# A change to a kernel

A Trainium2 kernel in Tile for eight cores. Each change is traced through the code before it is run; then its result is given, and at the end why.

## The kernel

This version passes the check below.

~~~python
import ml_dtypes
import numpy as np
import concourse.bass as bass
from concourse import mybir
from concourse.masks import make_identity
F32 = mybir.dt.float32
BF = mybir.dt.bfloat16
F16 = mybir.dt.float16
A = mybir.AluOpType
AF = mybir.ActivationFunctionType
X = mybir.AxisListType.X
EPS = 1e-5
LN_SHIFT = 56
def input_shard_spec():
    return {
        "x": (("core_a", "core_b"), None, None),
        "ctx_1024": (("core_a", "core_b"), None, None),
        "L0_ffn_w12": (("core_a", "core_b", "hbm"), None, None),
        "L0_ffn_w3": (("core_a", "core_b", "hbm"), None, None),
    }
def kernel(tc, ins, outs):
    nc = tc.nc
    ET = mybir.EngineType
    with tc.sbuf_pool(name="sb", bufs=1) as sb, tc.psum_pool(name="ps", bufs=1) as pp:
        with tc.manual_schedule(engines={ET.PE, ET.Activation, ET.DVE}):
            every = body(tc, nc, ins, sb, pp)
        nc.sync.dma_start(
            out=outs[0].rearrange("b (p h) f -> p b (h f)", h=2), in_=every[:].rearrange("p (b h) f -> p b (h f)", h=2)
        )
def body(tc, nc, ins, sb, pp):
    V, S, G, T = nc.vector, nc.scalar, nc.gpsimd, nc.tensor
    col = lambda n: ins[n][:].rearrange("(p o) -> p o", o=1)
    row = lambda n: ins[n][:].rearrange("(o f) -> o f", o=1)
    t_ = lambda n, shape, dt=BF: sb.tile(shape, dt, name=n)
    bank = lambda b, n, shape, dt=F32: pp.tile(shape, dt, name=n, tag=f"b{b}")
    def load(eng, n, shape, src):
        t = t_(n, shape)
        eng.dma_start(out=t[:], in_=src)
        return t
    def mm(o, l, r, start=False, stop=False):
        T.matmul(o, l, r, start=start, stop=stop)
    pid = nc.vector.partition_id()
    half = nc.vector.snap(pid % 2)
    xt = load(nc.sync, "xt", [128, 2, 128], ins["x"][0].rearrange("(p h) d -> p h d", h=2))
    cx = load(S, "cx", [128, 2, 128], ins["ctx_1024"][0].rearrange("(p h) d -> p h d", h=2))
    wk = load(nc.sync, "wk", [128, 128], ins["L0_xattn_wk"][:, :])
    pb = load(S, "pb", [128, 2, 256], ins["L0_xattn_pos_bias"].rearrange("(p h) j -> p h j", h=2))
    S.preload_act_table_set("natural_log_exp_and_others")
    bq = load(nc.sync, "bq", [128, 1], col("L0_xattn_bq"))
    wq = load(nc.sync, "wq", [128, 128], ins["L0_xattn_wq"][:, :])
    wv = load(nc.sync, "wv", [128, 128], ins["L0_xattn_wv"][:, :])
    wo = load(nc.sync, "wo", [128, 128], ins["L0_xattn_wo"][:, :])
    w12 = load(nc.sync, "w12", [128, 2, 2, 128], ins["L0_ffn_w12"][0].rearrange("(c p t) d -> p c t d", c=2, t=2))
    w3 = load(nc.sync, "w3", [128, 128, 2], ins["L0_ffn_w3"][0].rearrange("d (p t) -> d p t", t=2))
    w1 = load(nc.sync, "w1", [128, 128, 4], ins["L0_xattn_w1"].rearrange("d (p t) -> d p t", t=4))
    w2 = load(nc.sync, "w2", [128, 4, 128], ins["L0_xattn_w2"].rearrange("(p t) d -> p t d", t=4))
    gw = load(nc.sync, "gw", [8, 128], ins["L0_ffn_gate_w"][:, :])
    cst = t_("cst", [128, 1], F32)
    V.memset(cst[:], EPS)
    eps = cst[:, 0:1]
    ones = t_("ones", [128, 128])
    V.memset(ones[:], 1.0)
    onesm = t_("onesm", [128, 128])
    V.memset(onesm[:], 1.0 / 128)
    def const_pair(v):
        hi = float(np.float32(np.array(v, ml_dtypes.bfloat16)))
        return hi, v - hi
    def mean_tile(n, v):
        t = t_(n, [128, 128])
        hi, lo = const_pair(2 * v)
        V.memset(t[0:64, :], hi)
        V.memset(t[64:128, :], lo)
        return t
    E1 = mean_tile("E1", EPS)
    E2 = mean_tile("E2", EPS * EPS)
    em = t_("em", [128, 2, 128])
    for i, v in enumerate(const_pair(EPS / 128)):
        V.memset(em[:, i, :], v)
    idn = t_("idn", [128, 128])
    make_identity(nc, idn[:])
    M2 = t_("M2", [128, 257])
    G.memset(M2[:], -1.0)
    G.affine_select(out=M2[:], in_=M2[:], compare_op=A.is_ge, fill=0.0, base=1 + 31, pattern=[[-1, 257]], channel_multiplier=2)
    G.affine_select(out=M2[:], in_=M2[:], compare_op=A.is_ge, fill=0.0, base=31 - 1, pattern=[[1, 257]], channel_multiplier=-2)
    bv = load(G, "bv", [1, 128], row("L0_xattn_bv"))
    gg = t_("gg", [128, 2])
    G.dma_start(out=gg[:, 0:1], in_=ins["g_xattn"][:].partition_broadcast(128))
    G.dma_start(out=gg[:, 1:2], in_=ins["g_ffn"][:].partition_broadcast(128))
    gamma = load(G, "gamma", [128, 1], col("L0_xattn_gamma"))
    beta = load(G, "beta", [128, 1], col("L0_xattn_beta"))
    bo = load(G, "bo", [128, 1], col("L0_xattn_bo"))
    b1 = load(G, "b1", [1, 512], row("L0_xattn_b1"))
    b2 = load(G, "b2", [128, 1], col("L0_xattn_b2"))
    st = t_("st", [128, 2, 6], F32)
    mv = t_("mv", [128, 2, 2], F32)
    for i in range(2):
        V.bn_stats(st[:, i, :], xt[:, i, :])
    for i in range(2):
        V.bn_aggr(mv[:, i, :], st[:, i, :])
    lnv = t_("lnv", [128, 2], F32)
    rstd = t_("rstd", [128, 2], F32)
    S.activation(lnv[:], mv[:, :, 1], AF.Ln, bias=eps)
    S.activation(rstd[:], lnv[:], AF.Exp, scale=-0.5)
    xc = t_("xc", [128, 2, 128])
    for i in range(2):
        V.tensor_scalar(xc[:, i, :], xt[:, i, :], mv[:, i, 0:1], None, A.subtract)
    embp = [bank(i, f"embp{i}", [128, 128]) for i in range(2)]
    dg = t_("dg", [128, 2, 128], F16)
    embT = t_("embT", [128, 256])
    for i in range(2):
        mm(embp[i][:], cx[:, i, :], idn[:], start=True)
    for i in range(2):
        V.tensor_scalar(dg[:, i, :], idn[:], rstd[:, i : i + 1], None, A.mult)
        mm(embp[i][:], xc[:, i, :], dg[:, i, :], stop=True)
        S.copy(embT[:, 128 * i : 128 * i + 128], embp[i][:])
    w = t_("w", [128, 256])
    V.tensor_tensor(w[:], pb[:].rearrange("p h j -> p (h j)")[:, bass.ds(half * 256, 256)], M2[:, bass.ds(1 - half, 256)], A.mult)
    nmw = t_("nmw", [128, 1], F32)
    V.tensor_reduce(nmw[:], w[:], axis=X, op=A.min)
    ew = t_("ew", [128, 128, 2])
    S.activation(ew[:].rearrange("p a b -> p (a b)"), w[:], AF.Exp, bias=nmw[:], scale=-1.0)
    embO = t_("embO", [128, 128])
    V.tensor_copy(embO[:], embT[:, bass.ds(half * 128, 128)])
    kTp = bank(2, "kTp", [128, 256])
    mm(kTp[:], wk[:], embT[:], start=True, stop=True)
    kp = [bank(b, f"kp{b}", [128, 128]) for b in (3, 1)]
    for i in range(2):
        mm(kp[i][:], embT[:, 128 * i : 128 * i + 128], wk[:], start=True)
    qp = bank(0, "qp", [128, 128])
    mm(qp[:], wq[:], embO[:], start=True, stop=True)
    C = t_("C", [128, 128])
    G.tensor_tensor(C[:], idn[:], onesm[:], A.subtract)
    mk = t_("mk", [128, 1], F32)
    V.reduce_max(mk[:], kTp[:], axis=X)
    nbq = t_("nbq", [128, 1], F32)
    G.tensor_scalar(nbq[:], bq[:], -1.0, None, A.mult)
    eq = t_("eq", [128, 128], F32)
    S.activation(eq[:], qp[:], AF.Exp, scale=-1.0, bias=nbq[:])
    ewp = bank(5, "ewp", [128, 2, 128], BF)
    for i in range(2):
        T.transpose(ewp[:, i, :], ew[:, :, i], idn[:])
    dmk = t_("dmk", [128, 128])
    V.tensor_scalar(dmk[:], idn[:], mk[:], -1.0, A.mult, A.mult)
    V.tensor_scalar(eq[:], eq[:], 1.0, 2.0**-LN_SHIFT, A.add, A.mult)
    ewT = t_("ewT", [128, 2, 128])
    S.copy(ewT[:], ewp[:])
    vp = bank(4, "vp", [128, 2, 128])
    for i in range(2):
        mm(vp[:, i, :], ones[0:1, :], bv[:], start=True)
        mm(vp[:, i, :], embT[:, 128 * i : 128 * i + 128], wv[:], stop=True)
    for i in range(2):
        mm(kp[i][:], ones[:], dmk[:], stop=True)
    ek = t_("ek", [128, 2, 128])
    vb = t_("vb", [128, 2, 128])
    S.activation(ek[:, 0, :], kp[0][:], AF.Exp)
    S.activation(ek[:, 1, :], kp[1][:], AF.Exp)
    S.copy(vb[:], vp[:])
    sig = t_("sig", [128, 128], F32)
    V.reciprocal(sig[:], eq[:])
    ekv = t_("ekv", [128, 2, 128])
    denp = bank(0, "denp", [128, 128])
    nump = bank(2, "nump", [128, 128])
    wtp = bank(6, "wtp", [128, 6, 128], BF)
    for i in range(4):
        T.transpose(wtp[:, i, :], w12[:, i // 2, i % 2, :], idn[:])
    for i in range(2):
        mm(denp[:], ek[:, i, :], ewT[:, i, :], start=i == 0, stop=i == 1)
    for i in range(2):
        V.tensor_tensor(ekv[:, i, :], ek[:, i, :], vb[:, i, :], A.mult)
        mm(nump[:], ekv[:, i, :], ewT[:, i, :], start=i == 0, stop=i == 1)
    lnd = t_("lnd", [128, 128], F32)
    S.activation(lnd[:], denp[:], AF.Ln, scale=2.0**LN_SHIFT)
    rden = t_("rden", [128, 128])
    S.activation(rden[:], lnd[:], AF.Exp, scale=-1.0)
    wos = t_("wos", [128, 1], F32)
    V.reduce_sum(wos[:], wo[:], axis=X)
    ns = t_("ns", [128, 128])
    V.tensor_tensor(ns[:], sig[:], nump[:], A.mult)
    yT = t_("yT", [128, 128])
    V.tensor_tensor(yT[:], ns[:], rden[:], A.mult)
    G.tensor_scalar(wos[:], wos[:], 1.0 / 128, None, A.mult)
    woc = t_("woc", [128, 128])
    G.tensor_scalar(woc[:], wo[:], wos[:], None, A.subtract)
    gam = t_("gam", [128, 1], F32)
    G.tensor_copy(gam[:], gamma[:])
    tg = t_("tg", [128, 2], F32)
    S.activation(tg[:], gg[:], AF.Exp, scale=2.0)
    G.tensor_scalar(tg[:], tg[:], 1.0, None, A.add)
    V.reciprocal(tg[:], tg[:])
    G.tensor_scalar(tg[:], tg[:], -2.0, 1.0, A.mult, A.add)
    w2s = t_("w2s", [128, 4], F32)
    V.reduce_sum(w2s[:], w2[:], axis=X)
    G.tensor_scalar(w2s[:], w2s[:], 1.0 / 128, None, A.mult)
    w2c = t_("w2c", [128, 4, 128])
    for i in range(2):
        G.tensor_scalar(w2c[:, i, :], w2[:, i, :], w2s[:, i : i + 1], None, A.subtract)
    bb = t_("bb", [128, 1])
    G.tensor_tensor(bb[:], beta[:], b2[:], A.add)
    tgg = t_("tgg", [128, 1], F32)
    G.tensor_tensor(tgg[:], tg[:, 0:1], gam[:], A.mult)
    bet = t_("bet", [128, 1], F32)
    G.tensor_copy(bet[:], beta[:])
    tgb = t_("tgb", [128, 1])
    G.tensor_tensor(tgb[:], tg[:, 0:1], bet[:], A.mult)
    tgbB = tgb[:, 0:1].to_broadcast([128, 128])
    dgt = t_("dgt", [128, 128], F16)
    G.tensor_scalar(dgt[:], idn[:], tgg[:], None, A.mult)
    Cg = t_("Cg", [128, 128], F16)
    G.tensor_scalar(Cg[:], C[:], tgg[:], None, A.mult)
    for i in range(2):
        T.transpose(wtp[:, 4 + i, :], w3[:, :, i], idn[:])
    xTp = bank(7, "xTp", [128, 256], BF)
    for i in range(2):
        T.transpose(xTp[:, 128 * i : 128 * i + 128], xt[:, i, :], idn[:])
    z1a = bank(1, "z1a", [128, 128])
    z1b = bank(3, "z1b", [128, 128])
    for z in (z1a, z1b):
        mm(z[:], C[:], embO[:], start=True)
        mm(z[:], C[:], bo[:, 0:1].to_broadcast([128, 128]))
    cp = bank(5, "cp", [1, 512])
    mm(cp[:], beta[:], w1[:].rearrange("d p t -> d (p t)"), start=True)
    mm(z1a[:], woc[:], yT[:], stop=True)
    mm(z1b[:], woc[:], yT[:], stop=True)
    mm(cp[:], ones[0:1, 0:1], b1[:], stop=True)
    wTo = t_("wTo", [128, 768])
    S.copy(wTo[:, 0:512], wtp[:, 0:4, :].rearrange("p a b -> p (a b)"))
    sq1 = t_("sq1", [128, 128])
    S.activation(sq1[:], z1a[:], AF.Square)
    S.copy(wTo[:, 512:768], wtp[:, 4:6, :].rearrange("p a b -> p (a b)"))
    xTo = t_("xTo", [128, 128])
    V.tensor_copy(xTo[:], xTp[:, bass.ds(half * 128, 128)])
    z1g = t_("z1g", [128, 128])
    V.tensor_scalar(z1g[:], z1b[:], gam[:], None, A.mult)
    v1p = bank(4, "v1p", [128, 128])
    mm(v1p[:], onesm[:], E1[:], start=True)
    mm(v1p[:], onesm[:], sq1[:], stop=True)
    ln1 = t_("ln1", [128, 128], F32)
    S.activation(ln1[:], v1p[:], AF.Ln)
    std = t_("std", [128, 128])
    S.activation(std[:], ln1[:], AF.Exp, scale=0.5)
    crow = t_("crow", [1, 128, 4])
    V.tensor_copy(crow[:].rearrange("o p t -> o (p t)"), cp[:])
    for i in range(2, 4):
        V.tensor_scalar(w2c[:, i, :], w2[:, i, :], w2s[:, i : i + 1], None, A.subtract)
    up = bank(6, "up", [128, 128])
    hp = [bank(b, f"hp{b}", [128, 128]) for b in (0, 2, 5, 7)]
    for i in range(4):
        mm(hp[i][:], w1[:, :, i], z1g[:], start=True)
    mm(up[:], C[:], z1g[:], start=True)
    v2p = bank(1, "v2p", [128, 128])
    mm(v2p[:], onesm[:], E2[:], start=True)
    for i in range(2):
        mm(v2p[:], em[:, i, :], sq1[:])
    hr = t_("hr", [128, 4, 128])
    for i in range(4):
        mm(hp[i][:], crow[:, :, i], std[0:1, :], stop=True)
        if i % 2 == 0:
            S.activation(hr[:, i, :], hp[i][:], AF.Relu)
        else:
            V.tensor_scalar(hr[:, i, :], hp[i][:], 0.0, None, A.max)
    r2p = bank(3, "r2p", [1, 128])
    mm(r2p[:], bb[:], C[:], start=True, stop=True)
    r2 = t_("r2", [1, 128])
    S.copy(r2[:], r2p[:])
    for i in range(4):
        mm(up[:], w2c[:, i, :], hr[:, i, :])
    mm(up[:], r2[:], std[0:1, :], stop=True)
    squ = t_("squ", [128, 128])
    S.activation(squ[:], up[:], AF.Square)
    gwp = bank(0, "gwp", [128, 8])
    mm(gwp[:], gw[:], idn[0:8, 0:8], start=True, stop=True)
    gwT = t_("gwT", [128, 8])
    V.tensor_copy(gwT[:], gwp[:])
    gcp = bank(2, "gcp", [128, 8])
    mm(gcp[:], C[:], gwT[:], start=True, stop=True)
    gc = t_("gc", [128, 2, 8], F32)
    V.tensor_copy(gc[:, 0, :], gcp[:])
    V.tensor_scalar(gc[:, 1, :], gcp[:], tgg[:], None, A.mult)
    ghi = t_("ghi", [128, 2, 8])
    V.tensor_copy(ghi[:], gc[:])
    glo = t_("glo", [128, 2, 8])
    V.tensor_tensor(glo[:], gc[:], ghi[:], A.subtract)
    mm(v2p[:], onesm[:], squ[:], stop=True)
    ln2 = t_("ln2", [128, 128], F32)
    S.activation(ln2[:], v2p[:], AF.Ln)
    rs2 = t_("rs2", [128, 128], F32)
    S.activation(rs2[:], ln2[:], AF.Exp, scale=-0.5)
    uh = t_("uh", [128, 128], F16)
    V.tensor_tensor(uh[:], up[:], rs2[:], A.mult)
    x2t = bank(3, "x2t", [128, 128])
    mm(x2t[:], xTo[:], idn[:], start=True)
    mm(x2t[:], tgbB, idn[:])
    x2p = bank(4, "x2p", [128, 128])
    mm(x2p[:], C[:], xTo[:], start=True)
    mm(x2p[:], C[:], tgbB)
    scp = bank(5, "scp", [128, 8])
    for i, g in enumerate((ghi, glo)):
        mm(scp[:], xTo[:], g[:, 0, :], start=i == 0)
        mm(scp[:], tgbB, g[:, 0, :])
    mm(x2t[:], uh[:], dgt[:], stop=True)
    for i, g in enumerate((ghi, glo)):
        mm(scp[:], uh[:], g[:, 1, :], stop=i == 1)
    mm(x2p[:], Cg[:], uh[:], stop=True)
    st4 = t_("st4", [128, 6], F32)
    V.bn_stats(st4[:], x2t[:])
    m8 = t_("m8", [128, 8], F32)
    V.max(m8[:], scp[:])
    mv4 = t_("mv4", [128, 2], F32)
    V.bn_aggr(mv4[:], st4[:])
    nd = t_("nd", [128, 1], F32)
    V.tensor_scalar(nd[:], m8[:, 1:2], m8[:, 0:1], None, A.subtract)
    x2c = t_("x2c", [128, 128], F32)
    S.copy(x2c[:], x2p[:])
    ln4 = t_("ln4", [128, 1], F32)
    S.activation(ln4[:], mv4[:, 1:2], AF.Ln, bias=eps)
    rs4b = t_("rs4b", [128, 1])
    S.activation(rs4b[:], ln4[:], AF.Exp, scale=-0.5)
    rs4 = t_("rs4", [128, 1], F32)
    S.activation(rs4[:], ln4[:], AF.Exp, scale=-0.5)
    op = bank(3, "op", [128, 128])
    mm(op[:], xTo[:], idn[:], start=True)
    mm(op[:], tgbB, idn[:])
    mm(op[:], uh[:], dgt[:])
    rbp = bank(7, "rbp", [128, 128])
    mm(rbp[:], rs4b[:, 0:1].to_broadcast([128, 128]), idn[:], start=True, stop=True)
    ee = t_("ee", [128, 1], F32)
    S.activation(ee[:], nd[:], AF.Exp, scale=rs4[:])
    S.preload_act_table(AF.Silu)
    K1 = t_("K1", [128, 8], F32)
    V.tensor_scalar(K1[:], scp[:], m8[:, 1:2], tg[:, 1:2], A.is_ge, A.mult)
    K2 = t_("K2", [128, 8], F32)
    V.tensor_scalar(K2[:], scp[:], m8[:, 0:1], tg[:, 1:2], A.is_ge, A.mult)
    P2 = t_("P2", [128, 8], F32)
    V.tensor_tensor(P2[:], K1[:], K2[:], A.subtract)
    Q2 = t_("Q2", [128, 8], F32)
    V.tensor_tensor(Q2[:], K2[:], P2[:], A.subtract)
    hT = t_("hT", [128, 128], F16)
    V.tensor_tensor(hT[:], x2c[:], rbp[:], A.mult)
    p1 = t_("p1", [128, 1], F32)
    V.tensor_scalar(p1[:], ee[:], 1.0, None, A.add)
    V.reciprocal(p1[:], p1[:])
    prob = t_("prob", [128, 8])
    V.scalar_tensor_tensor(prob[:], Q2[:], p1[:], P2[:], A.mult, A.add)
    wT = t_("wT", [128, 8, 768])
    with tc.collective(replica_groups=[list(range(8))], shared_outs=[wT[:]], sems=1) as cc:
        (recv,) = cc.sems
        inc = cc.remote_dma_broadcast_einops(wT[:], wTo[:], remote_sem=recv, repeat="R p f -> S p R f")
        cc.wait_inc(recv, inc, acquire=[wT[:]])
    h1 = [bank(b, f"h1p{b}", [128, 4, 128]) for b in (0, 1, 2, 6)]
    def h1_group(g):
        for j in range(4):
            mm(h1[g][:, j, :], wT[:, 2 * g + j // 2, 128 * (j % 2) : 128 * (j % 2) + 128], hT[:], start=True, stop=True)
    h1_group(0)
    rhs2 = []
    for q in range(2):
        pbc = bank(4 + q, f"pbc{q}", [128, 4, 128])
        for e in range(4):
            mm(pbc[:, e, :], prob[:, 4 * q + e : 4 * q + e + 1].to_broadcast([128, 128]), idn[:], start=True, stop=True)
        r = t_(f"rhs2{q}", [128, 4, 128], F16)
        V.tensor_tensor(r[:], hT[:].unsqueeze(1).to_broadcast([128, 4, 128]), pbc[:], A.mult)
        rhs2.append(r)
    h1_group(1)
    h1_group(2)
    h1_group(3)
    hid = []
    def w3_group(g):
        for j in range(4):
            e = 2 * g + j // 2
            mm(op[:], hid[g][:, j, :], wT[:, e, 512 + 128 * (j % 2) : 640 + 128 * (j % 2)], stop=g == 3 and j == 3)
    for g in range(4):
        sl = t_(f"sl{g}", [128, 4, 128])
        S.activation(sl[:], h1[g][:], AF.Silu)
        h2 = bank((7, 4, 5, 0)[g], f"h2p{g}", [128, 4, 128])
        for j in range(4):
            e = 2 * g + j // 2
            mm(h2[:, j, :], wT[:, e, 256 + 128 * (j % 2) : 384 + 128 * (j % 2)], rhs2[e // 4][:, e % 4, :], start=True, stop=True)
        hd = t_(f"hid{g}", [128, 4, 128])
        V.tensor_tensor(hd[:], sl[:], h2[:], A.mult)
        hid.append(hd)
        if g > 0:
            w3_group(g - 1)
    w3_group(3)
    mine = t_("mine", [128, 128])
    V.tensor_copy(mine[:], op[:])
    every = t_("every", [128, 8, 128])
    with tc.collective(replica_groups=[list(range(8))], shared_outs=[every[:]], sems=1) as cc:
        (recv,) = cc.sems
        inc = cc.remote_dma_broadcast_einops(every[:], mine[:], remote_sem=recv, repeat="R p f -> S p R f")
        cc.wait_inc(recv, inc, acquire=[every[:]])
    return every
~~~

## The check

Each version is built for the chip and then run in the instruction-level simulator with its race detector on. The run must end, and the outputs must be finite and agree with the reference within bounds. A version can fail by a data race, a semaphore race, a deadlock, NaN or inf, wrong values, a read of memory that it has not written, or a refusal by the build. The simulator fills memory that was never written with NaN and refuses most reads of bytes that still belong to an earlier tile. Tile gives a tile its slot at its first write; tiles of one tag take their slots in the order in which the code first writes them, while other ready work may be reordered; a deadlock over slots is found when the kernel is built.

## Change 1, to the kernel above

~~~diff
--- before.py
+++ after.py
@@ -10,6 +10,7 @@
 AF = mybir.ActivationFunctionType
 X = mybir.AxisListType.X
 EPS = 1e-5
+W = (4, 6, 4, 2, 0, 4, 4)
 LN_SHIFT = 56
 def input_shard_spec():
     return {
@@ -39,29 +40,6 @@
         return t
     def mm(o, l, r, start=False, stop=False):
         T.matmul(o, l, r, start=start, stop=stop)
-    pid = nc.vector.partition_id()
-    half = nc.vector.snap(pid % 2)
-    xt = load(nc.sync, "xt", [128, 2, 128], ins["x"][0].rearrange("(p h) d -> p h d", h=2))
-    cx = load(S, "cx", [128, 2, 128], ins["ctx_1024"][0].rearrange("(p h) d -> p h d", h=2))
-    wk = load(nc.sync, "wk", [128, 128], ins["L0_xattn_wk"][:, :])
-    pb = load(S, "pb", [128, 2, 256], ins["L0_xattn_pos_bias"].rearrange("(p h) j -> p h j", h=2))
-    S.preload_act_table_set("natural_log_exp_and_others")
-    bq = load(nc.sync, "bq", [128, 1], col("L0_xattn_bq"))
-    wq = load(nc.sync, "wq", [128, 128], ins["L0_xattn_wq"][:, :])
-    wv = load(nc.sync, "wv", [128, 128], ins["L0_xattn_wv"][:, :])
-    wo = load(nc.sync, "wo", [128, 128], ins["L0_xattn_wo"][:, :])
-    w12 = load(nc.sync, "w12", [128, 2, 2, 128], ins["L0_ffn_w12"][0].rearrange("(c p t) d -> p c t d", c=2, t=2))
-    w3 = load(nc.sync, "w3", [128, 128, 2], ins["L0_ffn_w3"][0].rearrange("d (p t) -> d p t", t=2))
-    w1 = load(nc.sync, "w1", [128, 128, 4], ins["L0_xattn_w1"].rearrange("d (p t) -> d p t", t=4))
-    w2 = load(nc.sync, "w2", [128, 4, 128], ins["L0_xattn_w2"].rearrange("(p t) d -> p t d", t=4))
-    gw = load(nc.sync, "gw", [8, 128], ins["L0_ffn_gate_w"][:, :])
-    cst = t_("cst", [128, 1], F32)
-    V.memset(cst[:], EPS)
-    eps = cst[:, 0:1]
-    ones = t_("ones", [128, 128])
-    V.memset(ones[:], 1.0)
-    onesm = t_("onesm", [128, 128])
-    V.memset(onesm[:], 1.0 / 128)
     def const_pair(v):
         hi = float(np.float32(np.array(v, ml_dtypes.bfloat16)))
         return hi, v - hi
@@ -71,26 +49,52 @@
         V.memset(t[0:64, :], hi)
         V.memset(t[64:128, :], lo)
         return t
-    E1 = mean_tile("E1", EPS)
-    E2 = mean_tile("E2", EPS * EPS)
-    em = t_("em", [128, 2, 128])
-    for i, v in enumerate(const_pair(EPS / 128)):
-        V.memset(em[:, i, :], v)
+    xt = load(nc.sync, "xt", [128, 2, 128], ins["x"][0].rearrange("(p h) d -> p h d", h=2))
+    cx = load(S, "cx", [128, 2, 128], ins["ctx_1024"][0].rearrange("(p h) d -> p h d", h=2))
+    wk = load(nc.sync, "wk", [128, 128], ins["L0_xattn_wk"][:, :])
+    pb = load(S, "pb", [128, 2, 256], ins["L0_xattn_pos_bias"].rearrange("(p h) j -> p h j", h=2))
+    S.preload_act_table_set("natural_log_exp_and_others")
+    wq = load(nc.sync, "wq", [128, 128], ins["L0_xattn_wq"][:, :])
+    bq = load(nc.sync, "bq", [128, 1], col("L0_xattn_bq"))
+    wv = load(nc.sync, "wv", [128, 128], ins["L0_xattn_wv"][:, :])
+    bv = load(nc.sync, "bv", [128, 128], ins["L0_xattn_bv"][:].partition_broadcast(128))
+    wo = load(nc.sync, "wo", [128, 128], ins["L0_xattn_wo"][:, :])
+    w12 = load(nc.sync, "w12", [128, 2, 2, 128], ins["L0_ffn_w12"][0].rearrange("(c p t) d -> p c t d", c=2, t=2))
+    w1 = load(nc.sync, "w1", [128, 128, 4], ins["L0_xattn_w1"].rearrange("d (p t) -> d p t", t=4))
+    b1 = load(nc.sync, "b1", [128, 512], ins["L0_xattn_b1"][:].partition_broadcast(128))
+    w2 = load(nc.sync, "w2", [128, 4, 128], ins["L0_xattn_w2"].rearrange("(p t) d -> p t d", t=4))
+    w3 = load(nc.sync, "w3", [128, 128, 2], ins["L0_ffn_w3"][0].rearrange("d (p t) -> d p t", t=2))
+    gw = load(nc.sync, "gw", [8, 128], ins["L0_ffn_gate_w"][:, :])
+    cst = t_("cst", [128, 1], F32)
+    V.memset(cst[:], EPS)
+    eps = cst[:, 0:1]
+    ones = t_("ones", [128, 128])
+    V.memset(ones[:], 1.0)
+    onesm = t_("onesm", [128, 128])
+    V.memset(onesm[:], 1.0 / 128)
+    pid = nc.vector.partition_id()
+    half = nc.vector.snap(pid % 2)
     idn = t_("idn", [128, 128])
     make_identity(nc, idn[:])
     M2 = t_("M2", [128, 257])
     G.memset(M2[:], -1.0)
     G.affine_select(out=M2[:], in_=M2[:], compare_op=A.is_ge, fill=0.0, base=1 + 31, pattern=[[-1, 257]], channel_multiplier=2)
     G.affine_select(out=M2[:], in_=M2[:], compare_op=A.is_ge, fill=0.0, base=31 - 1, pattern=[[1, 257]], channel_multiplier=-2)
-    bv = load(G, "bv", [1, 128], row("L0_xattn_bv"))
+    beta = load(G, "beta", [128, 1], col("L0_xattn_beta"))
+    b2 = load(G, "b2", [128, 1], col("L0_xattn_b2"))
+    bo = load(G, "bo", [128, 1], col("L0_xattn_bo"))
+    gamma = load(G, "gamma", [128, 1], col("L0_xattn_gamma"))
     gg = t_("gg", [128, 2])
     G.dma_start(out=gg[:, 0:1], in_=ins["g_xattn"][:].partition_broadcast(128))
     G.dma_start(out=gg[:, 1:2], in_=ins["g_ffn"][:].partition_broadcast(128))
-    gamma = load(G, "gamma", [128, 1], col("L0_xattn_gamma"))
-    beta = load(G, "beta", [128, 1], col("L0_xattn_beta"))
-    bo = load(G, "bo", [128, 1], col("L0_xattn_bo"))
-    b1 = load(G, "b1", [1, 512], row("L0_xattn_b1"))
-    b2 = load(G, "b2", [128, 1], col("L0_xattn_b2"))
+    E1 = mean_tile("E1", EPS)
+    C = t_("C", [128, 128])
+    V.tensor_tensor(C[:], idn[:], onesm[:], A.subtract)
+    def warm(bank_tile, n):
+        for _ in range(n):
+            mm(bank_tile[:], onesm[:], ones[:], start=True, stop=True)
+    jnk = bank(7, "jnk0", [128, 128])
+    warm(jnk, W[0])
     st = t_("st", [128, 2, 6], F32)
     mv = t_("mv", [128, 2, 2], F32)
     for i in range(2):
@@ -101,25 +105,34 @@
     rstd = t_("rstd", [128, 2], F32)
     S.activation(lnv[:], mv[:, :, 1], AF.Ln, bias=eps)
     S.activation(rstd[:], lnv[:], AF.Exp, scale=-0.5)
-    xc = t_("xc", [128, 2, 128])
+    xc = t_("xc", [128, 2, 128], F16)
     for i in range(2):
         V.tensor_scalar(xc[:, i, :], xt[:, i, :], mv[:, i, 0:1], None, A.subtract)
+    xTp = bank(5, "xTp", [128, 256], BF)
+    for i in range(2):
+        T.transpose(xTp[:, 128 * i : 128 * i + 128], xt[:, i, :], idn[:])
+    xTo = t_("xTo", [128, 128])
+    V.tensor_copy(xTo[:], xTp[:, bass.ds(half * 128, 128)])
     embp = [bank(i, f"embp{i}", [128, 128]) for i in range(2)]
     dg = t_("dg", [128, 2, 128], F16)
-    embT = t_("embT", [128, 256])
+    embT = t_("embT", [128, 256], F16)
     for i in range(2):
         mm(embp[i][:], cx[:, i, :], idn[:], start=True)
+    warm(jnk, W[1])
     for i in range(2):
         V.tensor_scalar(dg[:, i, :], idn[:], rstd[:, i : i + 1], None, A.mult)
         mm(embp[i][:], xc[:, i, :], dg[:, i, :], stop=True)
         S.copy(embT[:, 128 * i : 128 * i + 128], embp[i][:])
+    warm(jnk, W[2])
     w = t_("w", [128, 256])
     V.tensor_tensor(w[:], pb[:].rearrange("p h j -> p (h j)")[:, bass.ds(half * 256, 256)], M2[:, bass.ds(1 - half, 256)], A.mult)
     nmw = t_("nmw", [128, 1], F32)
     V.tensor_reduce(nmw[:], w[:], axis=X, op=A.min)
     ew = t_("ew", [128, 128, 2])
     S.activation(ew[:].rearrange("p a b -> p (a b)"), w[:], AF.Exp, bias=nmw[:], scale=-1.0)
-    embO = t_("embO", [128, 128])
+    nbq = t_("nbq", [128, 1], F32)
+    V.tensor_scalar(nbq[:], bq[:], -1.0, None, A.mult)
+    embO = t_("embO", [128, 128], F16)
     V.tensor_copy(embO[:], embT[:, bass.ds(half * 128, 128)])
     kTp = bank(2, "kTp", [128, 256])
     mm(kTp[:], wk[:], embT[:], start=True, stop=True)
@@ -128,158 +141,157 @@
         mm(kp[i][:], embT[:, 128 * i : 128 * i + 128], wk[:], start=True)
     qp = bank(0, "qp", [128, 128])
     mm(qp[:], wq[:], embO[:], start=True, stop=True)
-    C = t_("C", [128, 128])
-    G.tensor_tensor(C[:], idn[:], onesm[:], A.subtract)
+    eq = t_("eq", [128, 128], F32)
+    S.activation(eq[:], qp[:], AF.Exp, scale=-1.0, bias=nbq[:])
+    vp = bank(4, "vp", [128, 2, 128])
+    for i in range(2):
+        mm(vp[:, i, :], idn[:], bv[:], start=True)
+        mm(vp[:, i, :], embT[:, 128 * i : 128 * i + 128], wv[:], stop=True)
+    ewp = bank(5, "ewp", [128, 2, 128], BF)
+    for i in range(2):
+        T.transpose(ewp[:, i, :], ew[:, :, i], idn[:])
+    wos = t_("wos", [128, 1], F32)
+    V.reduce_sum(wos[:], wo[:], axis=X)
     mk = t_("mk", [128, 1], F32)
     V.reduce_max(mk[:], kTp[:], axis=X)
-    nbq = t_("nbq", [128, 1], F32)
-    G.tensor_scalar(nbq[:], bq[:], -1.0, None, A.mult)
-    eq = t_("eq", [128, 128], F32)
-    S.activation(eq[:], qp[:], AF.Exp, scale=-1.0, bias=nbq[:])
-    ewp = bank(5, "ewp", [128, 2, 128], BF)
-    for i in range(2):
-        T.transpose(ewp[:, i, :], ew[:, :, i], idn[:])
+    woc = t_("woc", [128, 128], F16)
     dmk = t_("dmk", [128, 128])
+    V.tensor_scalar(woc[:], wo[:], 128.0, wos[:], A.mult, A.subtract)
     V.tensor_scalar(dmk[:], idn[:], mk[:], -1.0, A.mult, A.mult)
-    V.tensor_scalar(eq[:], eq[:], 1.0, 2.0**-LN_SHIFT, A.add, A.mult)
+    V.tensor_scalar(eq[:], eq[:], 1.0, 2.0 ** (7 - LN_SHIFT), A.add, A.mult)
     ewT = t_("ewT", [128, 2, 128])
     S.copy(ewT[:], ewp[:])
-    vp = bank(4, "vp", [128, 2, 128])
-    for i in range(2):
-        mm(vp[:, i, :], ones[0:1, :], bv[:], start=True)
-        mm(vp[:, i, :], embT[:, 128 * i : 128 * i + 128], wv[:], stop=True)
+    vb = t_("vb", [128, 2, 128])
+    S.copy(vb[:], vp[:])
+    wtp = bank(6, "wtp", [128, 6, 128], BF)
+    for i in range(2):
+        T.transpose(wtp[:, i, :], w12[:, i // 2, i % 2, :], idn[:])
     for i in range(2):
         mm(kp[i][:], ones[:], dmk[:], stop=True)
+    for i in range(2, 4):
+        T.transpose(wtp[:, i, :], w12[:, i // 2, i % 2, :], idn[:])
     ek = t_("ek", [128, 2, 128])
-    vb = t_("vb", [128, 2, 128])
     S.activation(ek[:, 0, :], kp[0][:], AF.Exp)
     S.activation(ek[:, 1, :], kp[1][:], AF.Exp)
-    S.copy(vb[:], vp[:])
     sig = t_("sig", [128, 128], F32)
     V.reciprocal(sig[:], eq[:])
     ekv = t_("ekv", [128, 2, 128])
     denp = bank(0, "denp", [128, 128])
     nump = bank(2, "nump", [128, 128])
-    wtp = bank(6, "wtp", [128, 6, 128], BF)
-    for i in range(4):
-        T.transpose(wtp[:, i, :], w12[:, i // 2, i % 2, :], idn[:])
     for i in range(2):
         mm(denp[:], ek[:, i, :], ewT[:, i, :], start=i == 0, stop=i == 1)
     for i in range(2):
         V.tensor_tensor(ekv[:, i, :], ek[:, i, :], vb[:, i, :], A.mult)
         mm(nump[:], ekv[:, i, :], ewT[:, i, :], start=i == 0, stop=i == 1)
+    wTo = t_("wTo", [128, 768])
+    S.copy(wTo[:, 0:256], wtp[:, 0:2, :].rearrange("p a b -> p (a b)"))
     lnd = t_("lnd", [128, 128], F32)
     S.activation(lnd[:], denp[:], AF.Ln, scale=2.0**LN_SHIFT)
     rden = t_("rden", [128, 128])
     S.activation(rden[:], lnd[:], AF.Exp, scale=-1.0)
-    wos = t_("wos", [128, 1], F32)
-    V.reduce_sum(wos[:], wo[:], axis=X)
+    w2s = t_("w2s", [128, 4], F32)
+    V.reduce_sum(w2s[:], w2[:], axis=X)
     ns = t_("ns", [128, 128])
     V.tensor_tensor(ns[:], sig[:], nump[:], A.mult)
-    yT = t_("yT", [128, 128])
+    yT = t_("yT", [128, 128], F16)
     V.tensor_tensor(yT[:], ns[:], rden[:], A.mult)
-    G.tensor_scalar(wos[:], wos[:], 1.0 / 128, None, A.mult)
-    woc = t_("woc", [128, 128])
-    G.tensor_scalar(woc[:], wo[:], wos[:], None, A.subtract)
+    bb = t_("bb", [128, 1])
+    G.tensor_tensor(bb[:], beta[:], b2[:], A.add)
+    bet = t_("bet", [128, 1], F32)
+    G.tensor_copy(bet[:], beta[:])
     gam = t_("gam", [128, 1], F32)
     G.tensor_copy(gam[:], gamma[:])
+    w2c = t_("w2c", [128, 4, 128], F16)
+    for i in range(2):
+        G.tensor_scalar(w2c[:, i, :], w2[:, i, :], 128.0, w2s[:, i : i + 1], A.mult, A.subtract)
+    z1a = bank(1, "z1a", [128, 128])
+    z1b = bank(3, "z1b", [128, 128])
+    for z in (z1a, z1b):
+        mm(z[:], C[:], embO[:], start=True)
+        mm(z[:], C[:], bo[:, 0:1].to_broadcast([128, 128]))
+    rg = bank(0, "rg", [128, 136])
+    mm(rg[:, 0:128], bb[:, 0:1].to_broadcast([128, 128]), C[:], start=True, stop=True)
+    mm(rg[:, 128:136], gw[:], idn[0:8, 0:8], start=True, stop=True)
+    cp = bank(5, "cp", [128, 512])
+    mm(cp[:], beta[:, 0:1].to_broadcast([128, 128]), w1[:].rearrange("d p t -> d (p t)"), start=True)
+    mm(z1a[:], woc[:], yT[:], stop=True)
+    mm(z1b[:], woc[:], yT[:], stop=True)
+    mm(cp[:], idn[:], b1[:], stop=True)
+    for i in range(2):
+        T.transpose(wtp[:, 4 + i, :], w3[:, :, i], idn[:])
+    r2 = t_("r2", [128, 128], F16)
+    S.activation(r2[:], rg[:, 0:128], AF.Copy, scale=1.0 / 128)
+    gwT = t_("gwT", [128, 8])
+    S.copy(gwT[:], rg[:, 128:136])
+    sq1 = t_("sq1", [128, 128])
+    S.activation(sq1[:], z1a[:], AF.Square)
     tg = t_("tg", [128, 2], F32)
     S.activation(tg[:], gg[:], AF.Exp, scale=2.0)
     G.tensor_scalar(tg[:], tg[:], 1.0, None, A.add)
+    S.copy(wTo[:, 256:512], wtp[:, 2:4, :].rearrange("p a b -> p (a b)"))
+    z1g = t_("z1g", [128, 128], F16)
+    V.tensor_scalar(z1g[:], z1b[:], gam[:], None, A.mult)
+    v1p = bank(4, "v1p", [128, 128])
+    mm(v1p[:], onesm[:], E1[:], start=True)
+    mm(v1p[:], onesm[:], sq1[:], stop=True)
+    ln1 = t_("ln1", [128, 128], F32)
+    S.activation(ln1[:], v1p[:], AF.Ln)
+    std = t_("std", [128, 128], F16)
+    S.activation(std[:], ln1[:], AF.Exp, scale=0.5)
+    S.copy(wTo[:, 512:768], wtp[:, 4:6, :].rearrange("p a b -> p (a b)"))
+    crow = t_("crow", [128, 128, 4], F16)
+    V.tensor_scalar(crow[:].rearrange("o p t -> o (p t)"), cp[:], 1.0 / 128, None, A.mult)
     V.reciprocal(tg[:], tg[:])
     G.tensor_scalar(tg[:], tg[:], -2.0, 1.0, A.mult, A.add)
-    w2s = t_("w2s", [128, 4], F32)
-    V.reduce_sum(w2s[:], w2[:], axis=X)
-    G.tensor_scalar(w2s[:], w2s[:], 1.0 / 128, None, A.mult)
-    w2c = t_("w2c", [128, 4, 128])
-    for i in range(2):
-        G.tensor_scalar(w2c[:, i, :], w2[:, i, :], w2s[:, i : i + 1], None, A.subtract)
-    bb = t_("bb", [128, 1])
-    G.tensor_tensor(bb[:], beta[:], b2[:], A.add)
+    for i in range(2, 4):
+        V.tensor_scalar(w2c[:, i, :], w2[:, i, :], 128.0, w2s[:, i : i + 1], A.mult, A.subtract)
     tgg = t_("tgg", [128, 1], F32)
     G.tensor_tensor(tgg[:], tg[:, 0:1], gam[:], A.mult)
-    bet = t_("bet", [128, 1], F32)
-    G.tensor_copy(bet[:], beta[:])
-    tgb = t_("tgb", [128, 1])
+    tgb = t_("tgb", [128, 1], F16)
     G.tensor_tensor(tgb[:], tg[:, 0:1], bet[:], A.mult)
     tgbB = tgb[:, 0:1].to_broadcast([128, 128])
     dgt = t_("dgt", [128, 128], F16)
     G.tensor_scalar(dgt[:], idn[:], tgg[:], None, A.mult)
     Cg = t_("Cg", [128, 128], F16)
     G.tensor_scalar(Cg[:], C[:], tgg[:], None, A.mult)
-    for i in range(2):
-        T.transpose(wtp[:, 4 + i, :], w3[:, :, i], idn[:])
-    xTp = bank(7, "xTp", [128, 256], BF)
-    for i in range(2):
-        T.transpose(xTp[:, 128 * i : 128 * i + 128], xt[:, i, :], idn[:])
-    z1a = bank(1, "z1a", [128, 128])
-    z1b = bank(3, "z1b", [128, 128])
-    for z in (z1a, z1b):
-        mm(z[:], C[:], embO[:], start=True)
-        mm(z[:], C[:], bo[:, 0:1].to_broadcast([128, 128]))
-    cp = bank(5, "cp", [1, 512])
-    mm(cp[:], beta[:], w1[:].rearrange("d p t -> d (p t)"), start=True)
-    mm(z1a[:], woc[:], yT[:], stop=True)
-    mm(z1b[:], woc[:], yT[:], stop=True)
-    mm(cp[:], ones[0:1, 0:1], b1[:], stop=True)
-    wTo = t_("wTo", [128, 768])
-    S.copy(wTo[:, 0:512], wtp[:, 0:4, :].rearrange("p a b -> p (a b)"))
-    sq1 = t_("sq1", [128, 128])
-    S.activation(sq1[:], z1a[:], AF.Square)
-    S.copy(wTo[:, 512:768], wtp[:, 4:6, :].rearrange("p a b -> p (a b)"))
-    xTo = t_("xTo", [128, 128])
-    V.tensor_copy(xTo[:], xTp[:, bass.ds(half * 128, 128)])
-    z1g = t_("z1g", [128, 128])
-    V.tensor_scalar(z1g[:], z1b[:], gam[:], None, A.mult)
-    v1p = bank(4, "v1p", [128, 128])
-    mm(v1p[:], onesm[:], E1[:], start=True)
-    mm(v1p[:], onesm[:], sq1[:], stop=True)
-    ln1 = t_("ln1", [128, 128], F32)
-    S.activation(ln1[:], v1p[:], AF.Ln)
-    std = t_("std", [128, 128])
-    S.activation(std[:], ln1[:], AF.Exp, scale=0.5)
-    crow = t_("crow", [1, 128, 4])
-    V.tensor_copy(crow[:].rearrange("o p t -> o (p t)"), cp[:])
-    for i in range(2, 4):
-        V.tensor_scalar(w2c[:, i, :], w2[:, i, :], w2s[:, i : i + 1], None, A.subtract)
+    hp = [bank(b, f"hp{b}", [128, 128]) for b in (0, 2, 7, 5)]
+    for i in range(3):
+        mm(hp[i][:], w1[:, :, i], z1g[:], start=True)
+    gcp = bank(3, "gcp", [128, 8])
+    mm(gcp[:], C[:], gwT[:], start=True, stop=True)
+    jnk = bank(1, "jnk1", [128, 128])
+    warm(jnk, W[3])
+    mm(hp[3][:], w1[:, :, 3], z1g[:], start=True)
+    hr = t_("hr", [128, 4, 128], F16)
+    for i in range(4):
+        mm(hp[i][:], crow[:, :, i], std[:], stop=True)
+        if i % 2 == 0:
+            S.activation(hr[:, i, :], hp[i][:], AF.Relu, scale=1.0 / 128)
+        else:
+            V.tensor_scalar(hr[:, i, :], hp[i][:], 0.0, 1.0 / 128, A.max, A.mult)
+    gc = t_("gc", [128, 2, 8], F32)
+    S.copy(gc[:, 0, :], gcp[:])
     up = bank(6, "up", [128, 128])
-    hp = [bank(b, f"hp{b}", [128, 128]) for b in (0, 2, 5, 7)]
+    mm(up[:], C[:], z1g[:], start=True)
+    mm(up[:], r2[:], std[:])
+    warm(jnk, W[4])
     for i in range(4):
-        mm(hp[i][:], w1[:, :, i], z1g[:], start=True)
-    mm(up[:], C[:], z1g[:], start=True)
+        mm(up[:], w2c[:, i, :], hr[:, i, :], stop=i == 3)
+    squ = t_("squ", [128, 128])
+    S.activation(squ[:], up[:], AF.Square)
+    E2 = mean_tile("E2", EPS * EPS)
+    em = t_("em", [128, 2, 128])
+    for i, v in enumerate(const_pair(EPS / 128)):
+        V.memset(em[:, i, :], v)
     v2p = bank(1, "v2p", [128, 128])
     mm(v2p[:], onesm[:], E2[:], start=True)
     for i in range(2):
         mm(v2p[:], em[:, i, :], sq1[:])
-    hr = t_("hr", [128, 4, 128])
-    for i in range(4):
-        mm(hp[i][:], crow[:, :, i], std[0:1, :], stop=True)
-        if i % 2 == 0:
-            S.activation(hr[:, i, :], hp[i][:], AF.Relu)
-        else:
-            V.tensor_scalar(hr[:, i, :], hp[i][:], 0.0, None, A.max)
-    r2p = bank(3, "r2p", [1, 128])
-    mm(r2p[:], bb[:], C[:], start=True, stop=True)
-    r2 = t_("r2", [1, 128])
-    S.copy(r2[:], r2p[:])
-    for i in range(4):
-        mm(up[:], w2c[:, i, :], hr[:, i, :])
-    mm(up[:], r2[:], std[0:1, :], stop=True)
-    squ = t_("squ", [128, 128])
-    S.activation(squ[:], up[:], AF.Square)
-    gwp = bank(0, "gwp", [128, 8])
-    mm(gwp[:], gw[:], idn[0:8, 0:8], start=True, stop=True)
-    gwT = t_("gwT", [128, 8])
-    V.tensor_copy(gwT[:], gwp[:])
-    gcp = bank(2, "gcp", [128, 8])
-    mm(gcp[:], C[:], gwT[:], start=True, stop=True)
-    gc = t_("gc", [128, 2, 8], F32)
-    V.tensor_copy(gc[:, 0, :], gcp[:])
-    V.tensor_scalar(gc[:, 1, :], gcp[:], tgg[:], None, A.mult)
+    G.tensor_scalar(gc[:, 1, :], gc[:, 0, :], tgg[:], None, A.mult)
     ghi = t_("ghi", [128, 2, 8])
-    V.tensor_copy(ghi[:], gc[:])
+    G.tensor_copy(ghi[:], gc[:])
     glo = t_("glo", [128, 2, 8])
-    V.tensor_tensor(glo[:], gc[:], ghi[:], A.subtract)
+    G.tensor_tensor(glo[:], gc[:], ghi[:], A.subtract)
     mm(v2p[:], onesm[:], squ[:], stop=True)
     ln2 = t_("ln2", [128, 128], F32)
     S.activation(ln2[:], v2p[:], AF.Ln)
@@ -297,6 +309,8 @@
     for i, g in enumerate((ghi, glo)):
         mm(scp[:], xTo[:], g[:, 0, :], start=i == 0)
         mm(scp[:], tgbB, g[:, 0, :])
+    jnk = bank(2, "jnk2", [128, 128])
+    warm(jnk, W[5])
     mm(x2t[:], uh[:], dgt[:], stop=True)
     for i, g in enumerate((ghi, glo)):
         mm(scp[:], uh[:], g[:, 1, :], stop=i == 1)
@@ -313,14 +327,15 @@
     S.copy(x2c[:], x2p[:])
     ln4 = t_("ln4", [128, 1], F32)
     S.activation(ln4[:], mv4[:, 1:2], AF.Ln, bias=eps)
-    rs4b = t_("rs4b", [128, 1])
-    S.activation(rs4b[:], ln4[:], AF.Exp, scale=-0.5)
     rs4 = t_("rs4", [128, 1], F32)
     S.activation(rs4[:], ln4[:], AF.Exp, scale=-0.5)
+    rs4b = t_("rs4b", [128, 1], F16)
+    S.activation(rs4b[:], ln4[:], AF.Exp, scale=-0.5)
     op = bank(3, "op", [128, 128])
     mm(op[:], xTo[:], idn[:], start=True)
     mm(op[:], tgbB, idn[:])
     mm(op[:], uh[:], dgt[:])
+    warm(jnk, W[6])
     rbp = bank(7, "rbp", [128, 128])
     mm(rbp[:], rs4b[:, 0:1].to_broadcast([128, 128]), idn[:], start=True, stop=True)
     ee = t_("ee", [128, 1], F32)
@@ -334,12 +349,12 @@
     V.tensor_tensor(P2[:], K1[:], K2[:], A.subtract)
     Q2 = t_("Q2", [128, 8], F32)
     V.tensor_tensor(Q2[:], K2[:], P2[:], A.subtract)
-    hT = t_("hT", [128, 128], F16)
-    V.tensor_tensor(hT[:], x2c[:], rbp[:], A.mult)
     p1 = t_("p1", [128, 1], F32)
     V.tensor_scalar(p1[:], ee[:], 1.0, None, A.add)
     V.reciprocal(p1[:], p1[:])
-    prob = t_("prob", [128, 8])
+    hT = t_("hT", [128, 128], F16)
+    V.tensor_tensor(hT[:], x2c[:], rbp[:], A.mult)
+    prob = t_("prob", [128, 8], F16)
     V.scalar_tensor_tensor(prob[:], Q2[:], p1[:], P2[:], A.mult, A.add)
     wT = t_("wT", [128, 8, 768])
     with tc.collective(replica_groups=[list(range(8))], shared_outs=[wT[:]], sems=1) as cc:
@@ -350,36 +365,55 @@
     def h1_group(g):
         for j in range(4):
             mm(h1[g][:, j, :], wT[:, 2 * g + j // 2, 128 * (j % 2) : 128 * (j % 2) + 128], hT[:], start=True, stop=True)
-    h1_group(0)
-    rhs2 = []
-    for q in range(2):
-        pbc = bank(4 + q, f"pbc{q}", [128, 4, 128])
-        for e in range(4):
-            mm(pbc[:, e, :], prob[:, 4 * q + e : 4 * q + e + 1].to_broadcast([128, 128]), idn[:], start=True, stop=True)
-        r = t_(f"rhs2{q}", [128, 4, 128], F16)
-        V.tensor_tensor(r[:], hT[:].unsqueeze(1).to_broadcast([128, 4, 128]), pbc[:], A.mult)
-        rhs2.append(r)
-    h1_group(1)
-    h1_group(2)
-    h1_group(3)
-    hid = []
+    h2 = {}
+    def h2_group(g):
+        h2[g] = bank((7, 4, 5, 0)[g], f"h2p{g}", [128, 4, 128])
+        for j in range(4):
+            e = 2 * g + j // 2
+            mm(h2[g][:, j, :], wT[:, e, 256 + 128 * (j % 2) : 384 + 128 * (j % 2)], rhs2[e // 2][:, e % 2, :], start=True, stop=True)
+    hid = [t_(f"hid{g}", [128, 4, 128], F16) for g in range(4)]
     def w3_group(g):
         for j in range(4):
             e = 2 * g + j // 2
             mm(op[:], hid[g][:, j, :], wT[:, e, 512 + 128 * (j % 2) : 640 + 128 * (j % 2)], stop=g == 3 and j == 3)
-    for g in range(4):
-        sl = t_(f"sl{g}", [128, 4, 128])
-        S.activation(sl[:], h1[g][:], AF.Silu)
-        h2 = bank((7, 4, 5, 0)[g], f"h2p{g}", [128, 4, 128])
-        for j in range(4):
-            e = 2 * g + j // 2
-            mm(h2[:, j, :], wT[:, e, 256 + 128 * (j % 2) : 384 + 128 * (j % 2)], rhs2[e // 4][:, e % 4, :], start=True, stop=True)
-        hd = t_(f"hid{g}", [128, 4, 128])
-        V.tensor_tensor(hd[:], sl[:], h2[:], A.mult)
-        hid.append(hd)
-        if g > 0:
-            w3_group(g - 1)
-    w3_group(3)
+    h1_group(0)
+    pbc = []
+    for q in range(2):
+        pbc.append(bank(4 + q, f"pbc{q}", [128, 4, 128]))
+        for e in range(4):
+            mm(pbc[q][:, e, :], prob[:, 4 * q + e : 4 * q + e + 1].to_broadcast([128, 128]), idn[:], start=True, stop=True)
+    h1_group(1)
+    rhs2 = []
+    def rhs_pair(g):
+        r = t_(f"rhs2{g}", [128, 2, 128], F16)
+        V.tensor_tensor(r[:], hT[:].unsqueeze(1).to_broadcast([128, 2, 128]), pbc[g // 2][:, 2 * (g % 2) : 2 * (g % 2) + 2, :], A.mult)
+        rhs2.append(r)
+    sl = [t_(f"sl{g}", [128, 4, 128], F16) for g in range(4)]
+    def silu(g):
+        S.activation(sl[g][:], h1[g][:], AF.Silu)
+    silu(0)
+    silu(1)
+    rhs_pair(0)
+    rhs_pair(1)
+    h2_group(0)
+    h1_group(2)
+    silu(2)
+    rhs_pair(2)
+    h2_group(1)
+    h1_group(3)
+    silu(3)
+    V.tensor_tensor(hid[0][:], sl[0][:], h2[0][:], A.mult)
+    rhs_pair(3)
+    h2_group(2)
+    w3_group(0)
+    V.tensor_tensor(hid[1][:], sl[1][:], h2[1][:], A.mult)
+    h2_group(3)
+    w3_group(1)
+    for g in range(2, 4):
+        hb = t_(f"h2b{g}", [128, 4, 128], F16)
+        S.copy(hb[:], h2[g][:])
+        V.tensor_tensor(hid[g][:], sl[g][:], hb[:], A.mult)
+        w3_group(g)
     mine = t_("mine", [128, 128])
     V.tensor_copy(mine[:], op[:])
     every = t_("every", [128, 8, 128])
~~~

### Trace

1. Hunks in order.
 - A table `W` of repeat counts is added.
 - Loads are regrouped. `bv` becomes [128,128] and `b1` [128,512], by `partition_broadcast` on the sync queue.
 - `C` moves to Vector. `warm` writes junk tiles: `jnk0` in b7, `jnk1` in b1, `jnk2` in b2.
 - `xc`, `embT`, `embO`, `woc`, `yT`, `w2c`, `r2`, `std`, `crow`, `z1g`, `hr`, `tgb`, `rs4b`, `prob`, `sl` and `hid` become F16.
 - `xTp` moves from b7 to b5. `rg` in b0 replaces `r2p` and `gwp`; `gcp` moves to b3. The `hp` banks become (0,2,7,5).
 - Factors 128 and 1/128 are folded into `woc`, `eq`, `w2c`, `hr`, `crow` and `r2`.
 - `wTo` is copied in three parts. `gc`, `ghi` and `glo` move to Scalar and GpSimd.
 - The expert loop is reordered, with four `rhs2` tiles of two experts each.

2. Scale of attention. Is the 128 in `woc` cancelled? `V.tensor_scalar(woc[:], wo[:], 128.0, wos[:], A.mult, A.subtract)` gives 128·wo − sum = 128·(wo − mean). `eq` becomes (1+e)·2^-49, so `sig` is 2^49·sigmoid. `rden` still carries 2^-56. `yT` is therefore y/128 and the product equals the old one. In F16, y/128 near 0.005 is far above the subnormals. The scale closes.

3. Scale of the FFN. `w2c` is 128·w2 − sum, with `w2s` no longer divided, so it is 128 times the centred weight. `hr` is relu/128 on both engines: `AF.Relu, scale=1.0 / 128`, and `0.0, 1.0 / 128, A.max, A.mult`. The product is unchanged.

4. The rank-one terms now contract over K=128. `mm(hp[i][:], crow[:, :, i], std[:], stop=True)`: are all 128 rows filled and equal? `cp` is written by a broadcast `beta` with 128 columns, then `mm(cp[:], idn[:], b1[:], stop=True)` with `b1` the same in each partition. All 128 rows equal beta·w1 + b1, and `crow` divides by 128. `std` comes from `v1p = onesm.T @ ...`, whose rows are alike. The sum of 128 equal terms gives the old value. `r2` has the same form: `rg[:, 0:128]` has equal rows, scaled by 1/128. `bv` through `idn` puts bv in each row of `vp`, as the K=1 product did.

5. Does `rg` hold two groups in one bank wrongly? `mm(rg[:, 0:128], ..., start=True, stop=True)` finishes before the second start. The Trainium skill's PSUM page states that `first_mm` clears written bits over the bank but not data. No later matmul adds to columns 0:128, so the first result stands. The same holds for `vp[:, 0, :]`, whose second matmul precedes the start on `vp[:, 1, :]`.

6. Slots of the bank tags, in order of first write.
 - b0: embp0, qp, denp, rg, hp0, h1p0, h2p3. The readers `lnd`, then `r2` and `gwT`, then `hr[0]`, then `silu(0)` each stand before the next writer in the code.
 - b1: embp1, kp1, z1a, jnk1, v2p, h1p1. `sq1` precedes `warm(jnk, W[3])`, 2 writes. `W[4]` is 0, so that call emits nothing.
 - b2: kTp, nump, hp2, jnk2, h1p2. `hr[1]` on Vector precedes jnk2, and the last of its 8 writes precedes h1 group 1.
 - b3: kp3, z1b, gcp, x2t, op. `z1g` reads z1b before gcp; `S.copy(gc[:, 0, :], gcp[:])` precedes x2t.
 - b4: vp, v1p, x2p, pbc0, h2p1.
 - b5: xTp, ewp, cp, hp5, scp, pbc1, h2p2. `xTo` is copied before `ewp`. `crow` stands before `mm(hp[3][:], ..., start=True)`.
 - b6: wtp, up, h1p6. All three `wTo` copies stand before `up`.
 - b7: jnk0 (4+6+4 writes), hp7, rbp, h2p0.

 No writer precedes, in the code, the last reader of the tile it replaces.

7. Can the three ordered engines wait in a circle? At `hp[3]`, TensorE waits for `crow` on Vector; `crow` needs `cp`, whose last matmul is earlier. `V.reciprocal(tg[:], tg[:])` waits for a GpSimd add that waits for the `tg` ACTIVATE, earlier on Scalar. `E2` and `em` are memset after `hr` on Vector and needed only by `v2p`, later on TensorE. No edge points forward.

8. `wtp` is shared by TensorE and Scalar. Transposes 2 and 3 are coded before the copy of columns 0:256, transposes 4 and 5 after it. Could a transpose collide with the copy in b6? Tile orders same-bank accesses of two engines within a tensor. The copy therefore waits for 2 and 3, and transposes 4 and 5 wait for the copy.

9. The expert tail by hand. `h2_group(g)` uses e = 2g and 2g+1, so `rhs2[e // 2][:, e % 2, :]` is `rhs2[g]`.
 - g=0: `rhs2[0]` exists, b7 was freed by `hT`.
 - g=1: b4 needs `rhs_pair(0)` and `rhs_pair(1)`, both coded before it.
 - g=2: b5 needs `rhs_pair(2)` and `(3)`. On Vector `rhs_pair(3)` follows `hid[0]`, which needs only `h2_group(0)`; no cycle.
 - g=3: b0 needs `silu(0)`.
 - `rhs_pair` reads `pbc[g // 2]` at columns 0:2 for g=0 and 2:4 for g=3, in range.
 - `w3_group` runs 0, 1, 2, 3 and stops at g=3, j=3. b3 sees no other start after `op`'s.

10. Operand rules. GpSimd now reads `gc`, `ghi`, `tgg` and `w2s`, all SBUF; `gcp` is read by Scalar. Each `hid` product has at most one PSUM input. F16 beside BF16 in one matmul already occurs in `mm(scp[:], uh[:], g[:, 1, :])`, a version that passes, with BF16 `g`; the Trainium skill gives no rule against it. `AF.Copy` with a scale is an ACTIVATE as the ScalarE page defines it: func(scale·in + bias). The reductions still write F32. The broadcast loads go from BF16 sources into BF16 tiles, with no cast. SBUF growth is a few KiB per partition at most.

11. First writes. `jnk` tiles are written and never read. `gc[:, 0, :]` is written before GpSimd reads it, and `gc[:, 1, :]` before `ghi`. `C` needs `idn` and `onesm`, both written earlier. `wTo` columns 0:256, 256:512 and 512:768 cover all 768 before the broadcast.

12. Weighing. No fault has appeared. The riskiest new access is the reuse of b5 by `hp[3]` while `cp` is open to Vector, closed by `crow` standing before `mm(hp[3][:], ..., start=True)`. What remains is F16 rounding and some builder check on scaled `AF.Copy`. The forecast is that it passes.

Verdict before the run: it passes the check (chance of passing: 87 in 100).

### Result

The version passed the check.

## Why change 1 passed

A near version deadlocked:

~~~text
concourse.bass_interp.DeadlockException: Deadlock detected!
Tile up_351 (needed by I-352, InstMatmult from kernel.py::42) is waiting for a slot of tag 'b6' of pool 'ps' (bufs=1); all of that tag's slots are held by wtp_252.
If the tiles on a line above must be live at the same time, raise bufs= for their tag or give some of them another tag.
Core 0, ins I-354, InstMatmult from kernel.py::42 deadlocked waiting for instruction I-352, InstMatmult from kernel.py::42 to start in instruction I-354
Core 0, ins I-356, InstMatmult from kernel.py::42 deadlocked waiting for instruction I-354, InstMatmult from kernel.py::42 to start in instruction I-356
[cut]
~~~

From that version to this one (the hunks that bear on the fault; 4 others are left out):

~~~diff
--- before.py
+++ after.py
@@ -239,4 +239,5 @@
     std = t_("std", [128, 128], F16)
     S.activation(std[:], ln1[:], AF.Exp, scale=0.5)
+    S.copy(wTo[:, 512:768], wtp[:, 4:6, :].rearrange("p a b -> p (a b)"))
     crow = t_("crow", [128, 128, 4], F16)
     V.tensor_scalar(crow[:].rearrange("o p t -> o (p t)"), cp[:], 1.0 / 128, None, A.mult)
@@ -296,5 +298,4 @@
     rs2 = t_("rs2", [128, 128], F32)
     S.activation(rs2[:], ln2[:], AF.Exp, scale=-0.5)
-    S.copy(wTo[:, 512:768], wtp[:, 4:6, :].rearrange("p a b -> p (a b)"))
     uh = t_("uh", [128, 128], F16)
     V.tensor_tensor(uh[:], up[:], rs2[:], A.mult)
~~~

It could most easily have broken at tag `b6`, which has one slot and is shared by `wtp`, `up` and, later, `h1p6`. In code order, `up` can take the slot only after the last read of `wtp`. That read is `S.copy(wTo[:, 512:768], wtp[:, 4:6, :]...)`, which now stands right after `S.activation(std[:], ...)`. Its data come only from earlier transposes, nothing before it on Scalar needs `up`, and it precedes `up`'s first write.

In the near version the same copy stood on Scalar after `S.activation(rs2[:], ln2[:], ...)`. `rs2` needs `ln2`, then `v2p`, `squ` and finally the finished `up`. `up` could not begin while `wtp` awaited that copy, and Scalar, held in order by `manual_schedule`, could not reach it. The circle was closed.

The message names the slot wait directly: "Tile up_351 (needed by I-352...) is waiting for a slot of tag 'b6'", held by `wtp_252`. I-354 and I-356 queue behind I-352. The Scalar side of the circle is read from the code, since the message is cut.

The deciding rule, from the message and the stated checker rules, is that a single slot passes on only after its holder's last access. The near version gave no program, so nothing reached a chip. This version on a chip: not run.

The trace in hindsight. Step 6 decided it: "All three `wTo` copies stand before `up`". Step 7's sampled edges do not include this one.

Step 9 is false where it says `hid[0]` "needs only `h2_group(0)`". `V.tensor_tensor(hid[0][:], sl[0][:], h2[0][:], A.mult)` also needs `sl[0]` from `silu(0)`, which stands earlier on Scalar, so no circle arises.

Step 6 names the wrong group for b2: the tile that follows `jnk2` there is `h1[2]`, written by `h1_group(2)`, while group 1 writes b1. The order it claims holds all the same.

Step 10's "BF16 sources" for the broadcast loads rests on unprinted input types. Step 2's "near 0.005" for y/128 is a guess.

The pass settles, for the builder and simulator, the doubts about F16 rounding and the scaled `AF.Copy`.

To carry over. When reads of a one-slot PSUM tile are moved in an order-held kernel, check that its last read does not depend, through any engine, on the tile that takes the slot next.
